# A change to a kernel

A Trainium2 kernel in raw Bass. Each change is traced through the code before it is run; then its result is given, and at the end why.

## The inputs

From the reference program:

~~~python
kernel_name = 'mk_conv_preact_d4_conv_nhwc256_r2_0079f7'
~~~

The reference program's inputs, by name, type and shape:

~~~text
x: float32 [4, 96, 96, 128]
L0_conv_W_qkv: float32 [128, 384]
L0_conv_b_qkv: float32 [384]
L0_conv_W_proj: float32 [128, 128]
L0_conv_b_proj: float32 [128]
L1_conv_w: float32 [3, 3, 4, 128]
L1_conv_b: float32 [128]
L1_conv_gamma: float32 [128]
L1_conv_beta: float32 [128]
L2_conv_w1: float32 [1, 1, 128, 32]
L2_conv_b1: float32 [1, 1, 1, 32]
L2_conv_w2: float32 [3, 3, 128, 32]
L2_conv_b2: float32 [1, 1, 1, 32]
L2_conv_w3: float32 [1, 1, 128, 1]
L2_conv_b3: float32 [1, 1, 1, 1]
L3_conv_w1: float32 [1, 1, 128, 32]
L3_conv_b1: float32 [1, 1, 1, 32]
L3_conv_w2: float32 [3, 3, 128, 32]
L3_conv_b2: float32 [1, 1, 1, 32]
L3_conv_w3: float32 [1, 1, 128, 1]
L3_conv_b3: float32 [1, 1, 1, 1]
~~~

## The kernel

This version passes the check below. Parts that the changes do not touch are left out, as marked.

~~~python
from contextlib import ExitStack
import numpy as np
import concourse.bass as bass
from concourse import mybir
F32 = mybir.dt.float32
F32R = mybir.dt.float32r
ALU = mybir.AluOpType
ACT = mybir.ActivationFunctionType
AX = mybir.AxisListType
P = 128
SIDE = 96
IMG = SIDE * SIDE
BANK = 512
HEADS, HD, WIN = 8, 16, 64
QUAD = 4 * WIN
# ... lines 16 to 19 left out
TR = 4
TILE = TR * SIDE
TILES = IMG // TILE
PITCH = SIDE + 2
# ... lines 24 to 31 left out
    rows, own = np.arange(OUT_P), np.arange(2 * P - CB)
# ... lines 33 to 50 left out
def wait(eng, sem, n):
    if not isinstance(n, int) or n > 0:
        eng.wait_ge(sem, n)
class Chain:
    def __init__(self, eng, sem):
        self.eng, self.sem, self.n = eng, sem, 0
# ... lines 57 to 60 left out
class Shared:
# ... lines 62 to 70 left out
        self.bank = [self.psum[:, i, :] for i in range(8)]
    def sb(self, ctx, name, shape, dt=F32):
        return ctx.enter_context(self.nc.sbuf_tensor(name, shape, dt))
    def sem(self, name):
        self.sems.append(self.nc.alloc_semaphore(name=name))
        return self.sems[-1]
# ... lines 77 to 82 left out
def split_product(nc, out, w_hi, w_lo, x_hi, x_lo, start=True, stop=True):
    nc.tensor.matmul(out, w_hi, x_hi, start=start, stop=False)
    nc.tensor.matmul(out, w_hi, x_lo, start=False, stop=False)
    return nc.tensor.matmul(out, w_lo, x_hi, start=False, stop=stop)
def as_f32(ap):
    return ap.bitcast(F32)
# ... lines 89 to 100 left out
        block = ctx.enter_context(nc.Block())
        @block.sync
        def _(sp):
            sp.dma_start(sh.const[:, :], const_dram).then_inc(const_in, 16)
            with sp.Fori(0, rounds) as g:
                for i in range(LOAD_RING):
                    sp.wait_ge(turned, g * CHUNKS + 2 * i + 2)
                    sp.dma_start(raw[:, i], x_v[:, i, :, bass.ds(g, 1), :].rearrange("p t g c -> p (t g) c"))\
                        .then_inc(raw_in[i], 16)
# ... lines 110 to 125 left out
        def _(act):
            act.sem_inc(kept, CHUNKS)
            with act.Fori(0, rounds) as g:
                for n in range(CHUNKS):
                    chunk = g * CHUNKS + n
                    act.wait_ge(turned, chunk + 1 + CHUNKS)
                    nc.scalar.activation(sh.x[:, bass.ds(chunk * BANK, BANK)], sh.bank[n][:, :],
                                         ACT.Copy).then_inc(kept, 1)
        @block.vector
        def _(dve):
            with dve.Fori(0, rounds) as g:
                for n in range(CHUNKS):
                    chunk = g * CHUNKS + n
                    dve.wait_ge(kept, chunk + 1 + CHUNKS)
                    nc.vector.bn_stats(sh.stats[:, bass.ds(chunk * 6, 6)],
                                       sh.x[:, bass.ds(chunk * BANK, BANK)]).then_inc(counted, 1)
# ... lines 142 to 149 left out
def group_norm_stage(sh, tag, chunks, centre_only=False):
# ... lines 151 to 154 left out
        chain, asked, rooted = sh.sem(f"{tag}_chain"), sh.sem(f"{tag}_asked"), sh.sem(f"{tag}_rooted")
# ... lines 156 to 158 left out
        block = ctx.enter_context(nc.Block())
        @block.tensor
        def _(pe):
            pe.wait_ge(to_average, 1)
            nc.tensor.matmul(mean_ps, gavg, t3[:, :], start=True, stop=True).then_inc(averaged, 1)
            pe.wait_ge(to_average, 2)
            nc.tensor.matmul(var_ps, gavg, t2[:, :], start=True, stop=True).then_inc(averaged, 1)
        @block.scalar
        def _(act):
            act.wait_ge(asked, 1)
            nc.scalar.activation(t2[:, :], t1[:, :], ACT.Sqrt).then_inc(rooted, 1)
# ... lines 170 to 195 left out
        self.first = b == r == 0
# ... lines 197 to 205 left out
def attention_stage(sh, w_dram, b_dram, tables_dram, x_rows):
    nc, B = sh.nc, sh.images
    with ExitStack() as ctx:
# ... lines 209 to 212 left out
        bias = sh.sb(ctx, "at_bias", [P, 6])
# ... lines 214 to 225 left out
        top = [sh.sb(ctx, f"at_top{p}", [P, HEADS]) for p in range(2)]
# ... lines 227 to 247 left out
        block = ctx.enter_context(nc.Block())
# ... lines 249 to 254 left out
            def spread(q, i):
                sp.wait_ge(s["k_r"], q + 1)
                if not is_prologue(q):
                    sp.wait_ge(s["scores"], q - 1)
                for h in range(HEADS):
                    sp.dma_start(k_bd[i][HD * h:HD * (h + 1), h % (HEADS // 2), :],
                                 k_r[i][HD * h:HD * (h + 1), :]).then_inc(kbd_in[i], 16)
# ... lines 262 to 400 left out
        def _(dve):
# ... lines 402 to 407 left out
            dve.sem_inc(s["shifted"], 2)
# ... lines 409 to 418 left out
            def step(n, j, row):
                i = j % 2
                dve.wait_ge(s["scores"], n + 1)
                for p in range(2):
                    src = ps_s[:, :, QUAD * p:QUAD * (p + 1)].rearrange("p b (h m) -> p b h m", m=WIN)
                    out = prob[i][p][:, :, :].rearrange("p (b h) m -> p b h m", b=2)
                    split = [P, 2, HEADS // 2, WIN]
                    dve.wait_ge(s["turned"], n * 2 + p + 1)
                    if row.masked:
                        table = tables[:, T_LIM:T_LIM + WIN].unsqueeze(1).unsqueeze(1).broadcast_to(split)
                        nc.vector.tensor_tensor(out, src, table, ALU.min).then_inc(s["limited"], 1)
                        src = out
# ... lines 431 to 462 left out
        def _(pe):
# ... lines 464 to 470 left out
            def project_in(q, i):
# ... lines 472 to 475 left out
                for m in (2, 3, 0, 1):
                    out = (ps_q, ps_k)[m // 2][:, m % 2 * QUAD:(m % 2 + 1) * QUAD]
                    cols = slice(m * P, (m + 1) * P)
# ... lines 479 to 556 left out
FIT = 6
SPAN = FIT + 2
CB = 16
BLOCKS_C = P // CB
GROUPS = SIDE // FIT
HALF = GROUPS // 2
ROW_AT = (0, 1, 7, 2, 3, 4, 5, 6)
OUT_P = FIT * CB
# ... lines 565 to 567 left out
def row_copy(sh, x_rows, b, n):
    image = sh.x[:, b * IMG:(b + 1) * IMG].rearrange("p (r c) -> p r c", c=SIDE)
    r = ROW_AT[n] if n < SPAN else (0, SPAN - 1)[n - SPAN]
    g0, g1 = (1 if r == 0 else 0), (GROUPS - 1 if r == SPAN - 1 else GROUPS)
    top = FIT * g0 - 1 + r
    if n >= SPAN:
        g0, g1, top = (0, 1, 0) if r == 0 else (GROUPS - 1, GROUPS, SIDE - 1)
    return (x_rows[b, ROW_AT.index(r), :, g0:g1, :], image[:, top:top + FIT * (g1 - g0 - 1) + 1:FIT, :])
def conv1_stage(sh, w_dram, b_dram, x_rows, y_dram):
# ... lines 577 to 580 left out
    with ExitStack() as ctx:
        w_hi = sh.sb(ctx, "c1_w_hi", [P, BLOCKS_C, 3, OUT_P], F32R)
        w_lo = sh.sb(ctx, "c1_w_lo", [P, BLOCKS_C, 3, OUT_P], F32R)
        bias = sh.sb(ctx, "c1_bias", [OUT_P, BLOCKS_C])
# ... lines 585 to 593 left out
        s = {n: sh.sem(f"c1_{n}") for n in (
            "w_in", "b_in", "gathered", "w_hi", "w_lo", "chain", "picked", "spread", "tables", "zeroed", "padded", "hi", "lo",
            "conv", "y_kept", "counted")}
        x_in, y_out = ([sh.sem(f"c1_{n}{i}") for i in range(2)] for n in ("x_in", "y_out"))
# ... lines 598 to 602 left out
        block = ctx.enter_context(nc.Block())
        @block.sync
        def _(sp):
            sp.dma_start(w, w_dram).then_inc(s["w_in"], 16)
            sp.dma_start(bias[:, :], b_dram).then_inc(s["b_in"], 16)
            def load(u):
                if u >= units:
                    return
                b, cb = where(u)
                if u >= 2:
                    sp.wait_ge(s["lo"], 2 * (u - 1))
                if u == (B - 1) * BLOCKS_C:
                    sp.wait_ge(s["gathered"], 16 * ROW_COPIES)
# ... lines 616 to 628 stand in the diff
                             y[0:OUT_P, u % 2, :, :].rearrange("p g x -> p (g x)")).then_inc(y_out[u % 2], 16)
            for i in range(2):
                sp.wait_ge(y_out[i], 16 * (units // 2))
        @block.gpsimd
        def _(pool):
            nc.gpsimd.memset(as_f32(ring_hi[:, :, :, :]), 0.0)
            nc.gpsimd.memset(as_f32(ring_lo[:, :, :, :]), 0.0).then_inc(s["zeroed"], 1)
            pool.wait_ge(s["zeroed"], 1)
            pool.wait_ge(s["tables"], 1)
            for u in range(units):
                pool.wait_ge(x_in[u % 2], 16 * (u // 2 + 1))
                for n, (r, g) in enumerate(((0, 0), (SPAN - 1, GROUPS - 1))):
                    part = slice(CB * ROW_AT.index(r), CB * (ROW_AT.index(r) + 1))
                    wait(pool, s["padded"], 2 * u + n)
# ... lines 643 to 645 left out
        def _(act):
            act.wait_ge(s["w_in"], 16)
            for cb in range(BLOCKS_C):
                nc.scalar.activation(w_hi[:, cb], w[:, cb], ACT.Copy).then_inc(s["w_hi"], 1)
# ... lines 650 to 652 left out
            def hi(h):
# ... lines 654 to 660 left out
                nc.scalar.activation(ring_hi[:, h % C1_RING, :, 1:1 + SIDE],
                                     raw[:, u % 2, h % 2 * HALF:(h % 2 + 1) * HALF, :], ACT.Identity,
                                     bias=minus[:, column(u)]).then_inc(s["hi"], 1)
            def keep_y(t):
# ... lines 665 to 672 left out
                nc.scalar.activation(y[0:OUT_P, u % 2, g:g + 4, :],
                                     sh.bank[t % C1_BANKS][0:OUT_P, 0:TILE].rearrange("p (g c) -> p g c", c=SIDE),
                                     ACT.Identity, scale=scale[0:OUT_P, column(u)],
                                     bias=bias[:, cb:cb + 1]).then_inc(s["y_kept"], 1)
# ... lines 677 to 683 left out
        def _(dve):
# ... lines 685 to 696 left out
            def lo(h):
# ... lines 698 to 720 left out
        def _(pe):
# ... lines 722 to 743 left out
def batch_norm_stage(sh, gb_dram, y_dram, x_dram):
# ... lines 745 to 750 left out
    with ExitStack() as ctx:
# ... lines 752 to 762 left out
        block = ctx.enter_context(nc.Block())
# ... lines 764 to 773 left out
        def _(sp):
            sp.dma_start(gb[:, :], gb_dram).then_inc(s["gb_in"], 16)
            def load(m):
                if m < halves:
                    g = m % 2 * APPLY_G
                    sp.dma_start(y[:, m % 3], y_dram[m // 2, :, :, g:g + APPLY_G, :]).then_inc(y_in[m % 3], 16)
# ... lines 780 to 788 left out
        def _(pe):
            pe.wait_ge(s["chain"], BLOCKS_C + 1)
            nc.tensor.matmul(mean_ps, sh.const[0:OUT_P, C_SAME:C_SAME + OUT_P], mean[:, :], start=True,
                             stop=True).then_inc(s["averaged"], 1)
            pe.wait_ge(s["chain"], BLOCKS_C + 5)
            for cb in range(BLOCKS_C):
                at = C_OWN + P - CB - CB * cb
                last = nc.tensor.matmul(total_ps, sh.const[0:OUT_P, at:at + P], both[:, cb, :],
                                        start=cb == 0, stop=cb == BLOCKS_C - 1)
            last.then_inc(s["averaged"], 1)
        @block.gpsimd
        def _(pool):
            for n in range(chunks):
                if by_pool(n):
                    pool.wait_ge(s["relu"], n + 1)
                    nc.gpsimd.tensor_tensor(rows_of(n), rows_of(n), y[:, n // FIT % 3, n % FIT, :, :], ALU.add)\
                        .then_inc(s["by_pool"], 1)
        @block.scalar
        def _(act):
            act.wait_ge(s["asked"], 1)
            nc.scalar.activation(t2[:, :], t1[:, :], ACT.Sqrt).then_inc(s["rooted"], 1)
            act.wait_ge(s["ready"], 1)
            for n in range(chunks):
                m = n // FIT
                act.wait_ge(y_in[m % 3], 16 * (m // 3 + 1))
                yt = y[:, m % 3, n % FIT, :, :]
                nc.scalar.activation(yt, yt, ACT.Relu, scale=scale[:, 0:1], bias=shift[:, 0:1]).then_inc(s["relu"], 1)
        @block.vector
        def _(dve):
# ... lines 818 to 835 left out
            nc.vector.tensor_tensor(shift[:, :], gb[:, 1:2], t1[:, :], ALU.subtract).then_inc(s["ready"], 1)
            for n in range(chunks):
                if not by_pool(n):
                    dve.wait_ge(s["relu"], n + 1)
                    nc.vector.tensor_tensor(rows_of(n), rows_of(n), y[:, n // FIT % 3, n % FIT, :, :], ALU.add)\
                        .then_inc(s["by_dve"], 1)
                if n % FIT == FIT - 1:
                    m = n // FIT
                    added(dve, m)
# ... lines 845 to 852 stand in the diff
IMG_STRIPS = TILES // STRIP_T
# ... lines 854 to 868 stand in the diff
    nc = sh.nc
    strips = sh.images * IMG_STRIPS
    tiles = strips * STRIP_T
    with ExitStack() as ctx:
        def sb(name, shape, dt=F32):
# ... lines 874 to 911 stand in the diff
                nc.tensor.transpose(sh.bank[0][0:32, 0:P], w[:, W_1:W_1 + 32],
                                    sh.const[:, C_ID:C_ID + P]).then_inc(s["pe_chain"], 1)
# ... lines 914 to 923 stand in the diff
                nc.tensor.matmul(bias_ps, m1[:, :], sh.gshift[:, 0:sh.images], start=True,
                                 stop=True).then_inc(s["pe_chain"], 1)
            @block.vector
            def _(dve):
# ... lines 928 to 942 stand in the diff
                    link(nc.vector.tensor_scalar(m1_f[:, b, :], m1[:, :], sh.gscale[:, b:b + 1], None, ALU.mult))
                link(nc.vector.tensor_copy(m1_hi[:, :, :], m1_f[:, :, :]))
                link(nc.vector.tensor_tensor(m1_lo[:, :, :], m1_f[:, :, :], as_f32(m1_hi[:, :, :]), ALU.subtract))
                dve.wait_ge(s["pe_chain"], 6)
                link(nc.vector.tensor_scalar(bias1[:, :], bias_ps, c1[:, 0:1], None, ALU.add))
# ... lines 948 to 957 left out
                link(nc.vector.tensor_tensor_scan(d2[:, :], d0[:, :], d1[:, :], w[:, W_B3:W_B3 + 1],
                                                  ALU.mult, ALU.add))
                link(nc.vector.tensor_tensor(d2[:, :], d2[:, :], sh.const[:, C_ID:C_ID + P], ALU.mult))
                link(nc.vector.reduce_sum(c3[:, :], d2[:, :], AX.X))
                link(nc.vector.tensor_scalar(scale1[:, :], sh.gscale[:, 0:sh.images], 1.0, None, ALU.add))
# ... lines 963 to 987 stand in the diff
        result = sh.stats[:, 0:TILE]
        inner = slice(1, 1 + SIDE)
        def grid(ap):
            return ap.rearrange("p (g c) -> p g c", c=SIDE)
        def acc(k):
            return ps_z[k % Z_BANKS][:, 0:TILE]
        def first(k):
            return k % IMG_STRIPS == 0
        def final(k):
            return k % IMG_STRIPS == IMG_STRIPS - 1
        def image(k):
            return slice(k // IMG_STRIPS, k // IMG_STRIPS + 1)
# ... lines 1000 to 1020 stand in the diff
            return 0 <= t < tiles
        steps = range(-2, strips + 6)
        block = ctx.enter_context(nc.Block())
        @block.sync
        def _(sp):
            def load(k):
                if has(k):
                    if k >= X_RING:
                        sp.wait_ge(x_out[(k - X_RING) % 2], 16 * ((k - X_RING) // 2 + 1))
                    sp.dma_start(x[:, k % X_RING, :], x_dram[:, k * STRIP:(k + 1) * STRIP]).then_inc(x_in[k % 3], 16)
            def turn(k, q):
                if has(k):
                    sp.wait_ge(relu[q], k + 1)
                    if k >= ROWS_RING:
                        sp.wait_ge(s["f"], STRIP_T * (k - ROWS_RING + 1))
# ... lines 1036 to 1049 stand in the diff
                        sp.wait_ge(s["updated"], STRIP_T * (k + 1))
                        sp.dma_start(x_dram[:, k * STRIP:(k + 1) * STRIP], x[:, k % X_RING, :])\
# ... lines 1052 to 1058 left out
            load(1)
            for k in steps:
                turn(k - 5, 3)
                if k >= 0:
# ... lines 1063 to 1077 stand in the diff
                    pool.wait_ge(s["x_hi"], t + 1)
                    wait(pool, s["s1"], t - 1)
                    nc.gpsimd.tensor_tensor(x_lo[t % 2][:, :], x_tile(t), as_f32(x_hi[t % 2][:, :]),
                                            ALU.subtract).then_inc(s["x_lo"], 1)
                    pool.wait_ge(s["x_lo"], t + 1)
# ... lines 1083 to 1113 stand in the diff
                    if t % STRIP_T == 0:
                        act.wait_ge(x_in[k % 3], 16 * (k // 3 + 1))
                    wait(act, s["s1"], t - 1)
                    wait(act, s["x_lo"], t - 1)
                    nc.scalar.activation(x_hi[t % 2][:, :], x_tile(t), ACT.Copy).then_inc(s["x_hi"], 1)
            def keep_a(t):
                if not has_tile(t):
# ... lines 1121 to 1140 stand in the diff
                        done = k - R_RING[q]
# ... lines 1142 to 1195 stand in the diff
                dve.wait_ge(s["f"], u + 1)
                dve.wait_ge(s["x_scaled"], u + 1)
                if out_dram is None:
                    xt = x_tile(u)
                    nc.vector.tensor_tensor(xt, xt, ps_f, ALU.add).then_inc(s["updated"], 1)
                    dve.wait_ge(s["updated"], u + 1)
                    nc.vector.bn_stats(sh.stats[:, u * 6:(u + 1) * 6], xt).then_inc(s["counted"], 1)
                else:
                    wait(dve, s["out_turned"], u)
                    nc.vector.tensor_tensor(result, x_tile(u), ps_f, ALU.add).then_inc(s["updated"], 1)
            def keep_out(u):
# ... lines 1207 to 1288 stand in the diff
                if out_dram is not None and has_tile(u):
                    pe.wait_ge(s["updated"], u + 1)
                    wait(pe, s["out_kept"], u)
                    for q in range(TILE // P):
# ... lines 1293 to 1295 left out
                t = at + TILE_LEAD
# ... lines 1297 to 1303 stand in the diff
                u = at - TURN_LAG
                if has_tile(u):
                    k, i = u // STRIP_T, u % STRIP_T * TR
# ... lines 1307 to 1309 left out
                    wait(pe, s["updated"], u)
                    nc.tensor.matmul(grid(ps_f), m3[:, :], rows[:, k % ROWS_RING, i:i + TR, :], start=True,
                                     stop=True).then_inc(s["f"], 1)
# ... lines 1313 to 1322 stand in the diff
                fold(k - 4, 2)
                mix(at + 3)
def program(nc, x, const, at_w, at_b, at_tables, c1_w, c1_b, bn, w2, w3, out):
    images = x.shape[0] // IMG
    with ExitStack() as ctx:
        sh = Shared(nc, ctx, images)
        y = nc.dram_tensor("y", [images, P, FIT, GROUPS, SIDE], F32, kind="Internal").ap()
        x_rows = nc.dram_tensor("x_rows", [images, SPAN, P, GROUPS, SIDE], F32, kind="Internal").ap()
# ... lines 1331 to 1346 left out
def row_taps(w):
    w = np.asarray(w).reshape(3, 3, 4, BLOCKS_C, CB // 4, 4)
    out = np.zeros((SPAN, CB // 4, 4, BLOCKS_C, 3, FIT, CB // 4, 4), np.float32)
    for at, r in enumerate(ROW_AT):
        for i in range(FIT):
            if 0 <= r - i <= 2:
# ... lines 1353 to 1374 stand in the diff
    out[:, W_1:W_1B] = w1
    out[:32, W_1B:W_B1] = w1.reshape(4, 32, 32).transpose(1, 0, 2).reshape(32, P)
    out[:32, W_B1] = b1.reshape(32)
    out[:, W_B2] = np.tile(b2.reshape(32), 4)
# ... lines 1379 to 1385 stand in the diff
    from concourse.bass_utils import run_bass_kernel_spmd
    x = np.asarray(inputs["x"])
    images = x.shape[0]
    wq, bq = np.asarray(inputs["L0_conv_W_qkv"]), np.asarray(inputs["L0_conv_b_qkv"])
# ... lines 1390 to 1396 left out
    arrays = {
# ... lines 1398 to 1403 left out
        "c1_b": np.tile(np.asarray(inputs["L1_conv_b"]).reshape(BLOCKS_C, CB).T, (FIT, 1)),
# ... lines 1405 to 1410 left out
    args = [nc.dram_tensor(k, v.shape, F32, kind="ExternalInput").ap() for k, v in arrays.items()]
    args.append(nc.dram_tensor("out", arrays["in_x"].shape, F32, kind="ExternalOutput").ap())
# ... lines 1413 to 1415 left out
~~~

## The check

Each version is built for the chip and then run in the instruction-level simulator with its race detector on. The run must end, and the outputs must be finite and agree with the reference within bounds. A version can fail by a data race, a semaphore race, a deadlock, NaN or inf, wrong values, a read of memory that it has not written, or a refusal by the build. The simulator fills memory that was never written with NaN and refuses most reads of bytes that still belong to an earlier tile.

## Change 1, to the kernel above

~~~diff
--- before.py
+++ after.py
@@ -616,13 +616,13 @@
                 sp.dma_start(raw[:, u % 2, :, :].rearrange("p g c -> p (g c)"),
                              x_rows[b, :, CB * cb:CB * (cb + 1)].rearrange("r c g x -> r c (g x)"))\
                     .then_inc(x_in[u % 2], 16)
-            load(0)
-            load(1)
+            for u in range(3):
+                load(u)
             for u in range(units):
+                load(u + 3)
                 if u < ROW_COPIES:
                     to, source = row_copy(sh, x_rows, B - 1, u)
                     sp.dma_start(to, source).then_inc(s["gathered"], 16)
-                load(u + 2)
                 b, cb = where(u)
                 sp.wait_ge(s["y_kept"], 4 * (u + 1))
                 sp.dma_start(y_dram[b, CB * cb:CB * (cb + 1)].rearrange("c i g x -> i c (g x)"),
@@ -845,8 +845,8 @@
                     for t in range(m * per_half, (m + 1) * per_half):
                         nc.vector.bn_stats(sh.stats[:, t * 6:(t + 1) * 6],
                                            sh.x[:, t * TILE:(t + 1) * TILE]).then_inc(s["counted"], 1)
-W_1, W_1B, W_B1, W_B2, W_3R, W_3C, W_B3, W_E, W_D, W_H, W_END = (
-    0, 32, 160, 161, 162, 290, 291, 292, 1156, 2308, 3460)
+W_1, W_1B, W_B1, W_B2, W_3R, W_3C, W_B3, W_SMALL = 0, 32, 160, 161, 162, 290, 291, 292
+W_E, W_D, W_END = W_SMALL, W_SMALL + 9 * 32, W_SMALL + 9 * 32 + 9 * P
 STRIP_T = 4
 STRIP = STRIP_T * TILE
 STRIP_ROWS = STRIP_T * TR
@@ -854,15 +854,14 @@
 BLOCKS = 4
 Z_BANKS = 5
 X_RING = 9
-A_RING = 2
-A_F = 8
+A_RING = 3
+GROUP_RING = 3 * STRIP_T
 OLD_RING = (2, 3, 4)
 R_RING = (5, 3, 3, 2)
 ROWS_RING = 2
 TURN_LAG = 22
 TILE_LEAD = 5
-STENCIL = [(i, dx) for i in (0, 1, 2, 3, -1, 4) for dx in range(3)]
-PARTS = (STENCIL[:4], STENCIL[4:11], STENCIL[11:])
+TAPS = [(dy, dx) for dy in (0, -1, 1) for dx in range(3)]
 def block_rows(i):
     return slice(32 * i, 32 * (i + 1))
 def stack_stage(sh, tag, w_dram, x_dram, out_dram=None):
@@ -874,38 +873,35 @@
             return sh.sb(ctx, f"{tag}_{name}", shape, dt)
         m1_hi, m1_lo = sb("m1_hi", [P, sh.images, P], F32R), sb("m1_lo", [P, sh.images, P], F32R)
         m3 = sb("m3", [P, P])
-        e_hi, e_lo = sb("e_hi", [P, 3, 9 * 32], F32R), sb("e_lo", [P, 3, 9 * 32], F32R)
-        d_hi, d_lo = sb("d_hi", [P, 3, 3, P], F32R), sb("d_lo", [P, 3, 3, P], F32R)
-        h_hi, h_lo = sb("h_hi", [P, 3, 3, P], F32R), sb("h_lo", [P, 3, 3, P], F32R)
+        taps = sb("taps", [P, W_END - W_SMALL])
+        e = taps[:, 0:W_D - W_E].rearrange("p (y x m) -> p y x m", y=3, x=3)
+        d = taps[:, W_D - W_E:W_END - W_E].rearrange("p (i x m) -> p i x m", i=3, x=3)
         b2, bias1, scale1, shift3 = sb("b2", [P, 1]), *(sb(n, [P, sh.images]) for n in ("bias1", "scale1", "shift3"))
         zero = sb("zero", [P, SIDE])
         s = {n: sh.sem(f"{tag}_{n}") for n in (
-            "w_in", "chain", "pe_chain", "split", "z_zeroed", "a_zeroed", "x_hi", "x_lo", "s1", "a_hi", "a_lo",
+            "w_in", "taps_in", "chain", "pe_chain", "grids_zeroed", "a_zeroed", "x_hi", "x_lo", "s1", "a",
             "top", "bottom", "z", "f", "x_scaled", "updated", "counted")}
-        conv, delta_f, delta_hi, delta_lo, next_hi, next_lo, prev_hi, prev_lo = (
+        conv, delta, lower, upper, shifted, old_kept = (
             [sh.sem(f"{tag}_{n}{i}") for i in range(3)] for n in (
-                "conv", "delta_f", "delta_hi", "delta_lo", "next_hi", "next_lo", "prev_hi", "prev_lo"))
+                "conv", "delta", "lower", "upper", "shifted", "old_kept"))
         relu = [sh.sem(f"{tag}_relu{q}") for q in range(BLOCKS)]
         x_in = [sh.sem(f"{tag}_x_in{i}") for i in range(3)]
         x_out = [sh.sem(f"{tag}_x_out{i}") for i in range(2)]
-        old_in = [[sh.sem(f"{tag}_old{q}_in{i}") for i in range(2)] for q in range(3)]
         rows_in = [[sh.sem(f"{tag}_rows{q}_in{i}") for i in range(2)] for q in range(BLOCKS)]
         if out_dram is not None:
             s.update({n: sh.sem(f"{tag}_{n}") for n in ("out_turned", "out_kept")})
         with ExitStack() as prep:
-            w = sh.sb(prep, f"{tag}_w", [P, W_END])
-            d = sh.sb(prep, f"{tag}_d", [32, 4, P + 1])
+            w = sh.sb(prep, f"{tag}_w", [P, W_SMALL])
+            dm = sh.sb(prep, f"{tag}_dm", [32, 4, P + 1])
             d0, d1, d2, m1 = (sh.sb(prep, f"{tag}_d{i}", [P, P]) for i in range(4))
             m1_f = sh.sb(prep, f"{tag}_m1_f", [P, sh.images, P])
             c1, c3 = sh.sb(prep, f"{tag}_c1", [P, 1]), sh.sb(prep, f"{tag}_c3", [P, 1])
             bias_ps = sh.bank[5][:, 0:sh.images]
-            weights = [(hi, lo, w[:, at:at + n].rearrange("p (i t m) -> p i t m", i=3, t=3))
-                       for hi, lo, at, n in ((d_hi, d_lo, W_D, 9 * P), (h_hi, h_lo, W_H, 9 * P))]
-            weights.append((e_hi, e_lo, w[:, W_E:W_E + 27 * 32].rearrange("p (t m) -> p t m", t=3)))
             block = prep.enter_context(nc.Block())
             @block.sync
             def _(sp):
-                sp.dma_start(w[:, :], w_dram).then_inc(s["w_in"], 16)
+                sp.dma_start(w[:, :], w_dram[:, 0:W_SMALL]).then_inc(s["w_in"], 16)
+                sp.dma_start(taps[:, :], w_dram[:, W_SMALL:W_END]).then_inc(s["taps_in"], 16)
             @block.tensor
             def _(pe):
                 pe.wait_ge(s["w_in"], 16)
@@ -914,10 +910,10 @@
                 for i in range(3):
                     pe.wait_ge(s["chain"], 2 + 2 * i)
                     nc.tensor.matmul(sh.bank[1 + i][0:32, 0:P + 1], w[0:32, W_1B + 32 * i:W_1B + 32 * (i + 1)],
-                                     d[:, i, :], start=True, stop=True).then_inc(s["pe_chain"], 1)
+                                     dm[:, i, :], start=True, stop=True).then_inc(s["pe_chain"], 1)
                 pe.wait_ge(s["chain"], 8)
                 for i in range(4):
-                    last = nc.tensor.transpose(sh.bank[4][:, 32 * i:32 * (i + 1)], d[:, i, 0:P],
+                    last = nc.tensor.transpose(sh.bank[4][:, 32 * i:32 * (i + 1)], dm[:, i, 0:P],
                                                sh.const[0:32, C_ID:C_ID + 32])
                 last.then_inc(s["pe_chain"], 1)
                 pe.wait_ge(s["chain"], 13)
@@ -928,15 +924,15 @@
                 link = Chain(dve, s["chain"])
                 dve.wait_ge(s["w_in"], 16)
                 dve.wait_ge(s["pe_chain"], 1)
-                link(nc.vector.tensor_copy(d[:, 0, 0:P], sh.bank[0][0:32, 0:P]))
-                link(nc.vector.tensor_copy(d[:, 0, P:P + 1], w[0:32, W_B1:W_B1 + 1]))
+                link(nc.vector.tensor_copy(dm[:, 0, 0:P], sh.bank[0][0:32, 0:P]))
+                link(nc.vector.tensor_copy(dm[:, 0, P:P + 1], w[0:32, W_B1:W_B1 + 1]))
                 for i in range(3):
                     dve.wait_ge(s["pe_chain"], 2 + i)
-                    link(nc.vector.tensor_tensor(d[:, i + 1, :], d[:, i, :], sh.bank[1 + i][0:32, 0:P + 1], ALU.add))
+                    link(nc.vector.tensor_tensor(dm[:, i + 1, :], dm[:, i, :], sh.bank[1 + i][0:32, 0:P + 1], ALU.add))
                     own = slice(32 * i, 32 * (i + 1))
-                    link(nc.vector.tensor_tensor(d[:, i + 1, own], d[:, i + 1, own], d[:, 0, own], ALU.subtract))
+                    link(nc.vector.tensor_tensor(dm[:, i + 1, own], dm[:, i + 1, own], dm[:, 0, own], ALU.subtract))
                 for i in range(4):
-                    link(nc.vector.tensor_copy(c1[32 * i:32 * (i + 1), :], d[:, i, P:P + 1]))
+                    link(nc.vector.tensor_copy(c1[32 * i:32 * (i + 1), :], dm[:, i, P:P + 1]))
                 dve.wait_ge(s["pe_chain"], 5)
                 link(nc.vector.tensor_copy(m1[:, :], sh.bank[4][:, 0:P]))
                 for b in range(sh.images):
@@ -963,25 +959,11 @@
                 link(nc.vector.tensor_scalar(shift3[:, :], sh.gshift[:, 0:sh.images], c3[:, 0:1], None, ALU.add))
                 link(nc.vector.tensor_copy(b2[:, :], w[:, W_B2:W_B2 + 1]))
                 link(nc.vector.memset(zero[:, :], 0.0))
-                dve.wait_ge(s["split"], 1)
-                for hi, lo, src in weights:
-                    link(nc.vector.tensor_tensor(lo[:], src, as_f32(hi[:]), ALU.subtract))
-                for i in (1, 2):
-                    link(nc.vector.memset(as_f32(h_lo[block_rows(i), :, :, :]), 0.0))
-            @block.scalar
-            def _(act):
-                act.wait_ge(s["w_in"], 16)
-                for hi, lo, src in weights:
-                    last = nc.scalar.activation(hi[:], src, ACT.Copy)
-                last.then_inc(s["split"], 1)
         x = sb("x", [P, X_RING, STRIP])
         x_hi, x_lo = ([sb(f"x_{n}{i}", [P, TILE], F32R) for i in range(2)] for n in ("hi", "lo"))
-        a_f = sb("a_f", [P, A_F // STRIP_T, STRIP_ROWS, SIDE])
-        a_hi, a_lo = (sb(f"ring_a_{n}", [P, A_RING, STRIP_ROWS + 2, PITCH], F32R) for n in ("hi", "lo"))
+        a = sb("a", [P, A_RING, STRIP_ROWS + 2, PITCH])
         old = [sb(f"old{q}", [P, OLD_RING[q], TILE]) for q in range(3)]
-        delta = sb("delta", [P, 2, TILE])
-        z_hi, z_lo = ([sb(f"ring_z{i}_{n}", [P, 2 * STRIP_T, PITCH], F32R) for i in range(3)] for n in ("hi", "lo"))
-        edge = [sb(f"edge{i}", [P, 2, STRIP_T, PITCH], F32R) for i in range(3)]
+        above, below = ([sb(f"{n}{i}", [P, GROUP_RING, PITCH]) for i in range(3)] for n in ("above", "below"))
         r = [sb(f"r{q}", [P, R_RING[q], TILE]) for q in range(BLOCKS)]
         rows = sb("rows", [P, ROWS_RING, STRIP_ROWS, SIDE])
         ps_z, ps_a, ps_f, ps_out = sh.bank[0:Z_BANKS], sh.bank[5][:, 0:TILE], sh.bank[6][:, 0:TILE], sh.bank[7][:, 0:TILE]
@@ -1000,21 +982,16 @@
         def x_tile(t):
             return x[:, t // STRIP_T % X_RING, t % STRIP_T * TILE:(t % STRIP_T + 1) * TILE]
         def groups(k):
-            return STRIP_T * (k % 2), STRIP_T * (k % 2) + STRIP_T
-        def neighbours(k):
-            lo, hi = groups(k)
-            up = [] if first(k) else [((k - 1) % 2, slice(0, STRIP_T - 1), slice(groups(k - 1)[0] + 1, groups(k - 1)[1])),
-                                      ((k - 1) % 2, slice(STRIP_T - 1, STRIP_T), slice(lo, lo + 1))]
-            if not first(k) and k % 2:
-                up = [((k - 1) % 2, slice(0, STRIP_T), slice(1, STRIP_T + 1))]
-            if final(k):
-                up += [(k % 2, slice(0, STRIP_T - 1), slice(lo + 1, hi)), (k % 2, slice(STRIP_T - 1, STRIP_T), None)]
-            if k % 2:
-                down = [(1, slice(0, STRIP_T), slice(lo - 1, hi - 1))]
-            else:
-                before = None if first(k) else slice(2 * STRIP_T - 1, 2 * STRIP_T)
-                down = [(0, slice(1, STRIP_T), slice(lo, hi - 1)), (0, slice(0, 1), before)]
-            return up, down
+            base = STRIP_T * k % GROUP_RING
+            return slice(base, base + STRIP_T)
+        def pieces(g0, g1, by):
+            out = []
+            while g0 < g1:
+                n = min(g1 - g0, GROUP_RING - g0 % GROUP_RING, GROUP_RING - (g0 + by) % GROUP_RING)
+                at, to = g0 % GROUP_RING, (g0 + by) % GROUP_RING
+                out.append((slice(to, to + n), slice(at, at + n)))
+                g0 += n
+            return out
         def has(k):
             return 0 <= k < strips
         def has_tile(t):
@@ -1036,14 +1013,6 @@
                     for i in range(BLOCKS):
                         sp.dma_start(rows[block_rows(q), k % ROWS_RING, i::TR, :],
                                      grid(r[q][block_rows(i), k % R_RING[q], :])).then_inc(rows_in[q][k % 2], 16)
-            def keep_old(k, q):
-                if has(k):
-                    sp.wait_ge(s["a_hi"], STRIP_T * (k + 1))
-                    if k >= OLD_RING[q]:
-                        sp.wait_ge(delta_f[q], k - OLD_RING[q] + 1)
-                    for i in range(BLOCKS):
-                        sp.dma_start(grid(old[q][block_rows(i), k % OLD_RING[q], :]),
-                                     a_f[block_rows(q), k % 2, i::TR, :]).then_inc(old_in[q][k % 2], 16)
             def store(k):
                 if has(k):
                     if out_dram is None:
@@ -1063,15 +1032,12 @@
                     load(k + 2)
                 for q in (1, 0, 2):
                     turn(k - 4, q)
-                for q in range(3):
-                    keep_old(k + 1, q)
                 store(k - 6)
             for i in range(2):
                 sp.wait_ge(x_out[i], 16 * ((strips + 1 - i) // 2))
         @block.gpsimd
         def _(pool):
-            nc.gpsimd.memset(as_f32(a_hi[:]), 0.0)
-            nc.gpsimd.memset(as_f32(a_lo[:]), 0.0).then_inc(s["a_zeroed"], 1)
+            nc.gpsimd.memset(a[:], 0.0).then_inc(s["a_zeroed"], 1)
             pool.wait_ge(s["a_zeroed"], 1)
             def low_x(t):
                 if has_tile(t):
@@ -1083,31 +1049,27 @@
                     at = image(t // STRIP_T)
                     nc.gpsimd.tensor_scalar(x_tile(t), x_tile(t), scale1[:, at], shift3[:, at], ALU.mult,
                                             ALU.add).then_inc(s["x_scaled"], 1)
-            def halo(k, row, src, edge_of_image, signal):
-                wait(pool, s["z"], k - 1)
-                for ring in (a_hi, a_lo):
-                    out = ring[:, k % A_RING, row, :]
-                    if edge_of_image:
-                        last = nc.gpsimd.memset(as_f32(out), 0.0)
-                    else:
-                        last = nc.gpsimd.tensor_copy(out, as_f32(ring[:, (k + 1) % A_RING, src, :]))
-                last.then_inc(s[signal], 1)
+            def halo(k, row, of, src, edge_of_image, signal):
+                wait(pool, s["z"], k - A_RING + 1)
+                out = a[:, k % A_RING, row, :]
+                if edge_of_image:
+                    nc.gpsimd.memset(out, 0.0).then_inc(s[signal], 1)
+                else:
+                    nc.gpsimd.tensor_copy(out, a[:, of % A_RING, src, :]).then_inc(s[signal], 1)
             for k in steps:
                 for p in range(STRIP_T):
                     if p == 0 and has(k):
                         if not final(k):
-                            pool.wait_ge(s["a_hi"], STRIP_T * (k + 1) + 1)
-                            pool.wait_ge(s["a_lo"], STRIP_T * (k + 1) + 1)
-                        halo(k, STRIP_ROWS + 1, 1, final(k), "bottom")
+                            pool.wait_ge(s["a"], STRIP_T * (k + 1) + 1)
+                        halo(k, STRIP_ROWS + 1, k + 1, 1, final(k), "bottom")
                     low_x(STRIP_T * k + p + TILE_LEAD + 1)
                     if p == 3 and has(k + 2):
-                        pool.wait_ge(s["a_hi"], STRIP_T * (k + 2))
-                        pool.wait_ge(s["a_lo"], STRIP_T * (k + 2))
-                        halo(k + 2, 0, STRIP_ROWS, first(k + 2), "top")
+                        pool.wait_ge(s["a"], STRIP_T * (k + 2))
+                        halo(k + 2, 0, k + 1, STRIP_ROWS, first(k + 2), "top")
         @block.scalar
         def _(act):
             act.wait_ge(s["a_zeroed"], 1)
-            act.wait_ge(s["z_zeroed"], 1)
+            act.wait_ge(s["grids_zeroed"], 1)
             def high_x(t):
                 if has_tile(t):
                     k = t // STRIP_T
@@ -1121,20 +1083,16 @@
                     return
                 k, at = t // STRIP_T, t % STRIP_T * TR
                 act.wait_ge(s["s1"], t + 1)
-                if t % STRIP_T == 0 and k >= 2:
-                    act.wait_ge(s["z"], k - 1)
-                    act.wait_ge(s["top"], k)
-                    for q in range(3):
-                        act.wait_ge(old_in[q][k % 2], 64 * (k // 2))
-                wait(act, s["a_lo"], t - A_F + 1)
-                bias = bias1[:, image(k)]
-                nc.scalar.activation(a_f[:, k % 2, at:at + TR, :], grid(ps_a), ACT.Relu, bias=bias)
-                nc.scalar.activation(a_hi[:, k % A_RING, 1 + at:1 + at + TR, inner], grid(ps_a), ACT.Relu,
-                                     bias=bias).then_inc(s["a_hi"], 1)
+                if t % STRIP_T == 0 and k >= A_RING:
+                    act.wait_ge(s["z"], k - A_RING + 1)
+                    act.wait_ge(s["top"], k - A_RING + 2)
+                    act.wait_ge(old_kept[2], k - A_RING + 1)
+                nc.scalar.activation(a[:, k % A_RING, 1 + at:1 + at + TR, inner], grid(ps_a), ACT.Relu,
+                                     bias=bias1[:, image(k)]).then_inc(s["a"], 1)
             def keep_r(k, q):
                 if has(k):
                     if q < 3:
-                        act.wait_ge(delta_f[q], k + 1)
+                        act.wait_ge(delta[q], k + 1)
                     else:
                         act.wait_ge(conv[2], k + 1)
                     if k >= R_RING[q]:
@@ -1142,54 +1100,45 @@
                         act.wait_ge(rows_in[q][done % 2], 64 * (done // 2 + 1))
                     nc.scalar.activation(r[q][:, k % R_RING[q], :], acc(k), ACT.Relu,
                                          bias=b2[:, 0:1]).then_inc(relu[q], 1)
-            def high_delta(k, i, e):
+            def spread(k, i):
                 if not has(k):
                     return
-                act.wait_ge(delta_f[i], k + 1)
+                act.wait_ge(delta[i], k + 1)
                 wait(act, conv[i], k - 1)
-                wait(act, prev_hi[i], k)
-                lo, hi = groups(k)
-                nc.scalar.activation(z_hi[i][:, lo:hi, inner], grid(delta[:, e % 2, :]), ACT.Copy)\
-                    .then_inc(delta_hi[i], 1)
-                act.wait_ge(delta_hi[i], k + 1)
-                up, down = neighbours(k)
-                for to, rows_, signal in ((up, block_rows(0), next_hi[i]), (down, block_rows(3), prev_hi[i])):
-                    for n, (slot, at, src) in enumerate(to):
-                        from_ = zero[rows_, :].unsqueeze(1) if src is None else as_f32(z_hi[i][rows_, src, inner])
-                        last = nc.scalar.activation(edge[i][rows_, slot, at, inner], from_, ACT.Copy)
-                        if at.stop == STRIP_T and to is up or to is down and n == len(to) - 1:
-                            last.then_inc(signal, 1)
+                nc.scalar.activation(above[i][0:96, groups(k), inner], below[i][0:96, groups(k), inner], ACT.Copy)\
+                    .then_inc(lower[i], 1)
+                to_next = pieces(STRIP_T * k, STRIP_T * (k + 1) - int(final(k)), 1)
+                for to, at in to_next:
+                    last = nc.scalar.activation(above[i][96:128, to, inner], below[i][96:128, at, inner], ACT.Copy)
+                if final(k):
+                    to = STRIP_T * (k + 1) % GROUP_RING
+                    last = nc.scalar.activation(above[i][96:128, to, inner], zero[96:128, :], ACT.Copy)
+                last.then_inc(upper[i], 1)
             for k in steps:
-                for p in range(STRIP_T):
-                    at = STRIP_T * k + p
-                    if p == 1:
-                        high_delta(k - 2, 1, 3 * k)
-                        keep_r(k - 2, 1)
-                    if p == 2:
-                        high_delta(k - 3, 2, 3 * k + 1)
-                        keep_r(k - 3, 2)
-                    if p == 3:
-                        high_delta(k, 0, 3 * k + 2)
-                        keep_r(k, 0)
-                        keep_r(k - 4, 3)
-                    keep_a(at + TILE_LEAD)
-                    high_x(at + TILE_LEAD + 1)
+                at = STRIP_T * k
+                spread(k - 2, 1)
+                keep_a(at + TILE_LEAD)
+                high_x(at + TILE_LEAD + 1)
+                keep_r(k - 2, 1)
+                keep_a(at + TILE_LEAD + 1)
+                high_x(at + TILE_LEAD + 2)
+                spread(k - 3, 2)
+                keep_a(at + TILE_LEAD + 2)
+                high_x(at + TILE_LEAD + 3)
+                keep_r(k - 3, 2)
+                spread(k, 0)
+                keep_r(k, 0)
+                keep_r(k - 4, 3)
+                keep_a(at + TILE_LEAD + 3)
+                high_x(at + TILE_LEAD + 4)
         @block.vector
         def _(dve):
             for i in range(3):
-                nc.vector.memset(as_f32(z_hi[i][:]), 0.0)
-                nc.vector.memset(as_f32(z_lo[i][:]), 0.0)
-                last = nc.vector.memset(as_f32(edge[i][:]), 0.0)
-            last.then_inc(s["z_zeroed"], 1)
-            dve.wait_ge(s["z_zeroed"], 1)
+                nc.vector.memset(above[i][:], 0.0)
+                last = nc.vector.memset(below[i][:], 0.0)
+            last.then_inc(s["grids_zeroed"], 1)
+            dve.wait_ge(s["grids_zeroed"], 1)
             dve.wait_ge(s["a_zeroed"], 1)
-            def low_a(t):
-                if has_tile(t):
-                    k, at = t // STRIP_T, t % STRIP_T * TR
-                    dve.wait_ge(s["a_hi"], t + 1)
-                    to = (slice(None), k % A_RING, slice(1 + at, 1 + at + TR), inner)
-                    nc.vector.tensor_tensor(a_lo[to], a_f[:, k % 2, at:at + TR, :], as_f32(a_hi[:])[to],
-                                            ALU.subtract).then_inc(s["a_lo"], 1)
             def update(u):
                 if not has_tile(u):
                     return
@@ -1207,82 +1156,92 @@
                 if out_dram is not None and has_tile(u):
                     dve.wait_ge(s["out_turned"], u + 1)
                     nc.vector.tensor_copy(x_tile(u), ps_out).then_inc(s["out_kept"], 1)
-            def low_delta(k, i, e):
+            def keep_old(k, q, parts):
+                if not has(k):
+                    return
+                dve.wait_ge(s["a"], STRIP_T * (k + 1))
+                wait(dve, delta[q], k - OLD_RING[q] + 1)
+                for i in parts:
+                    last = nc.vector.tensor_copy(grid(old[q][block_rows(i), k % OLD_RING[q], :]),
+                                                 a[block_rows(q), k % A_RING, 1 + i:1 + i + 3 * TR + 1:TR, inner])
+                if parts[-1] == BLOCKS - 1:
+                    last.then_inc(old_kept[q], 1)
+            def find_delta(k, i):
                 if not has(k):
                     return
                 if i:
                     dve.wait_ge(conv[i - 1], k + 1)
                 else:
                     dve.wait_ge(s["z"], k + 1)
-                dve.wait_ge(old_in[i][k % 2], 64 * (k // 2 + 1))
-                nc.vector.scalar_tensor_tensor(delta[:, e % 2, :], acc(k), b2[:, 0:1], old[i][:, k % OLD_RING[i], :],
-                                               ALU.add, ALU.subtract).then_inc(delta_f[i], 1)
-                lo, hi = groups(k)
-                wait(dve, prev_lo[i], k)
-                dve.wait_ge(delta_hi[i], k + 1)
-                dve.wait_ge(delta_f[i], k + 1)
-                nc.vector.tensor_tensor(z_lo[i][:, lo:hi, inner], grid(delta[:, e % 2, :]),
-                                        as_f32(z_hi[i][:, lo:hi, inner]), ALU.subtract).then_inc(delta_lo[i], 1)
-                dve.wait_ge(delta_lo[i], k + 1)
-                up, down = neighbours(k)
-                for to, of, into, signal in ((up, 0, 1, next_lo[i]), (down, 3, 2, prev_lo[i])):
-                    for n, (slot, at, src) in enumerate(to):
-                        from_ = zero[block_rows(of), :].unsqueeze(1) if src is None else \
-                            as_f32(z_lo[i][block_rows(of), src, inner])
-                        last = nc.vector.tensor_copy(edge[i][block_rows(into), slot, at, inner], from_)
-                        if at.stop == STRIP_T and to is up or to is down and n == len(to) - 1:
-                            last.then_inc(signal, 1)
+                wait(dve, conv[i], k - 2)
+                dve.wait_ge(old_kept[i], k + 1)
+                nc.vector.scalar_tensor_tensor(below[i][:, groups(k), inner], grid(acc(k)), b2[:, 0:1],
+                                               grid(old[i][:, k % OLD_RING[i], :]), ALU.add, ALU.subtract)\
+                    .then_inc(delta[i], 1)
+            def shift_below(k, i):
+                if not has(k):
+                    return
+                dve.wait_ge(lower[i], k + 1)
+                for to, at in pieces(STRIP_T * k + int(first(k)), STRIP_T * (k + 1), -1):
+                    last = nc.vector.tensor_copy(below[i][0:32, to, inner], above[i][0:32, at, inner])
+                if final(k):
+                    last = nc.vector.tensor_copy(below[i][0:32, groups(k).stop - 1, inner], zero[0:32, :])
+                last.then_inc(shifted[i], 1)
             for k in steps:
-                for p in range(STRIP_T):
-                    at = STRIP_T * k + p
-                    if p == 1:
-                        low_delta(k - 2, 1, 3 * k)
-                    if p == 2:
-                        low_delta(k - 3, 2, 3 * k + 1)
-                    if p == 3:
-                        low_delta(k, 0, 3 * k + 2)
-                    low_a(at + TILE_LEAD)
-                    update(at - TURN_LAG)
-                    keep_out(at - TURN_LAG - 1)
+                at = STRIP_T * k - TURN_LAG
+                find_delta(k - 2, 1)
+                keep_old(k, 0, (0, 1))
+                shift_below(k - 2, 1)
+                keep_old(k, 0, (2, 3))
+                update(at)
+                keep_out(at - 1)
+                keep_old(k, 1, (0, 1))
+                update(at + 1)
+                keep_out(at)
+                find_delta(k - 3, 2)
+                keep_old(k, 1, (2, 3))
+                shift_below(k - 3, 2)
+                update(at + 2)
+                keep_out(at + 1)
+                keep_old(k, 2, (0, 1))
+                find_delta(k, 0)
+                keep_old(k, 2, (2, 3))
+                shift_below(k, 0)
+                update(at + 3)
+                keep_out(at + 2)
         @block.tensor
         def _(pe):
+            pe.wait_ge(s["taps_in"], 16)
             def dense(k, part):
                 if not has(k):
                     return
                 if part == 0:
-                    pe.wait_ge(s["a_lo"], STRIP_T * (k + 1))
-                    pe.wait_ge(s["top"], k + 1)
+                    pe.wait_ge(s["a"], STRIP_T * (k + 1))
                     if k >= Z_BANKS:
                         pe.wait_ge(relu[3], k - Z_BANKS + 1)
+                if part == 1:
+                    pe.wait_ge(s["top"], k + 1)
                 if part == 2:
                     pe.wait_ge(s["bottom"], k + 1)
-                for i, dx in PARTS[part]:
-                    lhs = slice(32 * (4 - i), 32 * (4 - i) + P)
-                    at = (slice(None), k % A_RING, slice(1 + i, 1 + i + 3 * TR + 1, TR), slice(dx, dx + SIDE))
-                    last = split_product(nc, grid(acc(k)), e_hi[:, dx, lhs], e_lo[:, dx, lhs], a_hi[at], a_lo[at],
-                                         start=(i, dx) == STENCIL[0], stop=(i, dx) == STENCIL[-1])
+                for dy, dx in TAPS[3 * part:3 * part + 3]:
+                    for c in range(BLOCKS):
+                        rows_ = slice(1 + c + dy, 1 + c + dy + 3 * TR + 1, TR)
+                        last = nc.tensor.matmul(grid(acc(k)[block_rows(c), :]), e[:, dy + 1, dx, :],
+                                                a[:, k % A_RING, rows_, dx:dx + SIDE], start=(dy, dx) == TAPS[0],
+                                                stop=(dy, dx) == TAPS[-1], skip_group_check=True)
                 if part == 2:
                     last.then_inc(s["z"], 1)
             def fold(k, i):
                 if not has(k):
                     return
-                pe.wait_ge(delta_lo[i], k + 1)
+                pe.wait_ge(upper[i], k + 1)
+                pe.wait_ge(shifted[i], k + 1 if final(k) else k + 2)
                 pe.wait_ge(relu[i], k + 1)
-                lo, hi = groups(k)
-                out = grid(acc(k))
                 for dx in range(3):
-                    cols = slice(dx, dx + SIDE)
-                    for weight, value in ((d_hi, z_hi), (d_hi, z_lo), (d_lo, z_hi)):
-                        nc.tensor.matmul(out, weight[:, i, dx, :], value[i][:, lo:hi, cols], start=False,
-                                         stop=False, skip_group_check=True)
-                pe.wait_ge(next_hi[i], k + 1)
-                pe.wait_ge(next_lo[i], k + 1)
-                pe.wait_ge(prev_hi[i], k + 1)
-                pe.wait_ge(prev_lo[i], k + 1)
-                for dx in range(3):
-                    for weight in (h_hi, h_lo):
-                        last = nc.tensor.matmul(out, weight[:, i, dx, :], edge[i][:, k % 2, :, dx:dx + SIDE],
-                                                start=False, stop=dx == 2 and weight is h_lo, skip_group_check=True)
+                    for part, of in ((slice(0, 64), above), (slice(64, 128), below)):
+                        last = nc.tensor.matmul(grid(acc(k)[part, :]), d[:, i, dx, part],
+                                                of[i][:, groups(k), dx:dx + SIDE], start=False, stop=dx == 2,
+                                                skip_group_check=True)
                 last.then_inc(conv[i], 1)
             def mix(at):
                 u = at - TURN_LAG - 1
@@ -1297,7 +1256,7 @@
                 if has_tile(t):
                     pe.wait_ge(s["x_hi"], t + 1)
                     pe.wait_ge(s["x_lo"], t + 1)
-                    wait(pe, s["a_hi"], t)
+                    wait(pe, s["a"], t)
                     b = t // TILES
                     split_product(nc, ps_a, m1_hi[:, b, :], m1_lo[:, b, :], x_hi[t % 2][:, :],
                                   x_lo[t % 2][:, :]).then_inc(s["s1"], 1)
@@ -1313,10 +1272,10 @@
             for k in steps:
                 at = STRIP_T * k
                 dense(k, 0)
+                fold(k - 2, 0)
                 mix(at)
-                fold(k - 2, 0)
+                dense(k, 1)
                 mix(at + 1)
-                dense(k, 1)
                 fold(k - 3, 1)
                 mix(at + 2)
                 dense(k, 2)
@@ -1353,22 +1312,16 @@
                 for group in range(CB // 4):
                     out[at, group, :, :, :, i, group] = w[r - i, :, :, :, group].transpose(1, 2, 0, 3)
     return out.reshape(P, BLOCKS_C, 3, OUT_P)
-def shifted_taps(w2):
+def block_taps(w2):
     w2 = w2.reshape(3, 3, 4, 32, 32)
-    e = np.zeros((P, 3, 9, 32), np.float32)
+    e = w2.transpose(2, 3, 0, 1, 4).reshape(P, 9 * 32)
     d = np.zeros((4, 32, 3, 3, 4, 32), np.float32)
-    h = np.zeros((4, 32, 3, 3, 4, 32), np.float32)
-    for dy in (-1, 0, 1):
-        e[:, :, 4 - dy] = w2[1 + dy].transpose(1, 2, 0, 3).reshape(P, 3, 32)
-        taps = w2[1 + dy, :, :3].transpose(2, 1, 0, 3)
-        for i in range(4):
-            if 0 <= i + dy < 4:
-                d[i + dy, :, :, :, i] = taps
-        if dy:
-            to = 3 if dy == 1 else 0
-            for i in (0, 1) if dy == 1 else (2, 3):
-                h[i, :, :, :, to] = taps
-    return e.reshape(P, -1), d.reshape(P, -1), h.reshape(P, -1)
+    for c in range(4):
+        row = (0, 1, 2, -1) if c < 2 else (4, 1, 2, 3)
+        for block in range(4):
+            if abs(row[block] - c) <= 1:
+                d[block, :, :, :, c] = w2[row[block] - c + 1, :, :3].transpose(2, 1, 0, 3)
+    return e, d.reshape(P, -1)
 def pack_stack(w1, b1, w2, b2, w3, b3):
     out = np.zeros((P, W_END), np.float32)
     w1, w3 = w1.reshape(P, 32), w3.reshape(P)
@@ -1379,7 +1332,7 @@
     out[:, W_3R:W_3C] = w3[None]
     out[:, W_3C] = w3
     out[:, W_B3] = b3.reshape(1)
-    out[:, W_E:W_D], out[:, W_D:W_H], out[:, W_H:W_END] = shifted_taps(w2)
+    out[:, W_E:W_D], out[:, W_D:W_END] = block_taps(w2)
     return out
 def kernel(**inputs):
     import concourse.bacc as bacc
~~~

### Trace

1. Hunks in order.
 - conv1 SP: three loads up front, then `load(u + 3)` before the row copy. Touches `raw`, `x_in`, `lo`, `gathered`.
 - Constants: `A_RING` 3, `GROUP_RING` 12, `TAPS` replaces `STENCIL`, W_ offsets.
 - Stack setup: `taps` F32 with views `e` and `d`, new `taps_in`, `d` renamed `dm`, ACT prep block removed.
 - Buffers: `a` [P,3,18,98], `above`/`below` [P,12,98] x3 replace a_f/a_hi/a_lo/delta/z/edge.
 - `groups` and `pieces` replace `neighbours`.
 - SP `keep_old` moves to DVE; Pool halo works on one ring.
 - ACT: `keep_a`, `spread`. DVE: `find_delta`, `shift_below`, `keep_old`. PE: `dense`, `fold` in F32 on partition slices.
 - PE order: `fold(k-2,0)` before `mix(at)`, `dense(k,1)` before `mix(at+1)`. Host: `block_taps`.

2. conv1. Can `load(u+3)` block the store it needs? It waits `lo >= 2*(u+2)`, units 0..u+1. Unit u+1 writes y slot (u+1)%2, whose earlier user u-1 was stored in trip u-1, and its raw load was issued earlier. The exact ACT/DVE interleave is left out, but no printed wait closes a cycle. Raw slot (u+3)%2 was last used by unit u+1, which the wait covers.
 The `gathered` wait is reached in trip (B-1)*8-3. `row_copy` takes n up to 9, so ten copies are expected. The old code reached it in trip (B-1)*8-2; with B=2 that is trip 6 after seven copies, fewer than the eight row planes alone, so the passing version implies B>=3. The new trip is then at least 13, after all ten copies.

3. Space. Removed: a_f 12288, a_hi/lo 28224, delta 3072, z 18816, edge 9408, e/d/h 25344 = 97152 bytes per partition. Added: taps 5760, a 21168, above/below 28224 = 55152. The total shrinks. `w` and `dm` die with prep; `taps` belongs to the outer stack and survives. PE waits `taps_in` >= 16 before any use, and 288+1152 = 1440 columns fit `W_END - W_SMALL`.

4. Dense geometry. Block c reads rows 1+c+dy plus 0,4,8,12. The maximum is 5+12 = 17 of 18 rows. Part 0 has dy=0 and touches rows 1..16 only, so no halo is needed; part 1 (dy=-1) waits `top`, part 2 (dy=1) waits `bottom`. Four `start` matmuls hit one bank at partitions 0, 32, 64 and 96. Does one clear another's bits? The Trainium skill's PSUM page makes the zero region the bank times the quadrants written; each has M=32, one quadrant. They are different column tiles with full K, not different row tiles. Operands are F32 on both sides and the output is 4x96 = 384 columns in one bank.

5. Fold geometry. `above` holds rows (0,1,2,-1), `below` (4,1,2,3), as `block_taps` says. c=0 needs -1,0,1; c=1 needs 0,1,2; c=2 needs 1,2,3; c=3 needs 2,3,4. All are present, and the index `row-c+1` is the tap. The transpose (2,1,0,3) gives (in, layer, kx, out), matching `d`.

6. `pieces`. k=2, by 1: g=8 gives n=3 (8:11 to 9:12), then g=11 goes to 0. k=3, by -1: g=12 goes to 11 (n=1), then 13..15 go to 0:3. k=0 first: 1:4 go to 0:3. k=5 final: 8:11 go to 9:12 and zero goes to above slot 0, which strip 6 needs as its row -1; below slot 11 gets zero. IMG_STRIPS=6 keeps the last strip final, so `fold` never waits for a missing shift.

7. Is `above`/`below` reuse ordered? `find_delta(k)` overwrites slot k%3 after `conv[i] >= k-2`, meaning fold k-3, which itself waited `upper` and `shifted`. `spread(k)` also writes the first group of strip k+1, the slot of k-2; it waits `conv >= k-1`, fold k-2 done. `shift_below(k)` writes group 4k-1 of `below[0:32]`, which `spread(k-1)` read. `lower >= k+1` comes from a later instruction on ACT, strict FIFO by the VectorE/ScalarE queue statement in the skill. Fold k-1 waits `shifted >= k+1`, so it reads after the write. `shift_below(k)` reads `above[0:32]`; `spread(k+3)` waits fold k+1, whose `shifted` wait covers that read.

8. The `a` ring. `keep_a` of strip k waits z>=k-2 (dense k-3), top>=k-1 (the copy of strip k-3's row 16 into k-2) and old_kept[2]>=k-2. The old copies for q=0,1 precede q=2 on DVE. The bottom copy from strip k-3 preceded dense k-3's neighbour k-4, also before that z. Pool's top halo for k+2 waits a>=4(k+2) and z>=k; the bottom for k waits a>=4(k+1)+1. Pads are zeroed before ACT starts.

9. Old ring on DVE. `keep_old` copies rows 1+i+{0,4,8,12} into block i, matching the delta layout. `find_delta` waits `old_kept[i] >= k+1`, issued earlier: same step for i=0, two and three steps earlier for 1 and 2. Reuse waits such as delta[2]>=k-3 are met by step k-1. `find_delta` has one PSUM and one SBUF tensor input, so the different-quadrant hang clause does not apply.

10. Deadlock at a middle step k.
 - PE `fold(k-2,0)` needs `shifted[0] >= k`, the last shift of DVE step k-1, which needs `spread(k-1,0)` and z>=k: earlier.
 - mix(4k) gives s1 4k+6; ACT first needs delta[1] from conv[0]>=k-1, already issued.
 - `fold(k-3,1)` needs `shift_below(k-2,1)`, before any update on DVE.
 - `find_delta(k-3,2)` sits after update(4k-22) and update(4k-21), served by mix(4k) and mix(4k+1), then needs fold(k-3,1).
 - ACT reaches `spread(k-3,2)` after keep_a(4k+6), served by mix(4k+1).
 - `fold(k-4,2)` needs that spread and `shift_below(k-3,2)`; update(4k-20) comes after it on DVE and is served by mix(4k+2).
 - mix(4k+3) needs keep_a(4k+7) and high_x(4k+8), both before `keep_a(4k+8)`. `spread(k,0)` needs z>=k+1, reached in dense(k,2), ahead of mix(4k+3).
 No cycle. Startup at k=-2 and -1 only runs tiles and halos; the first top waits for 0. SP's turn/load/store order is unchanged.

11. PSUM. `keep_r` waits `delta[q]`, so ACT and DVE do not read a bank together; `fold(k,i)` waits `relu[i] >= k+1`. dense(k,0) reuses the bank after relu[3]>=k-4, strip k-5. Later folds accumulate with `start=False` on bits set by dense.

12. Weighing. No fault found. The riskiest access is `spread` writing `above[96:128]` into the next strip's slot, closed by `wait(act, conv[i], k - 1)`; next is `fold` reading `below[0:32]`, closed by `shifted >= k + 2`. Residual doubt is in left-out lines of prep and conv1. Forecast: the version should pass.

Verdict before the run: it passes the check (chance of passing: 84 in 100).

### Result

The version failed with a semaphore race.

~~~text
SemaphoreRace: Activation (I-26623) waits for semaphore $144 l2_x_in0 >= 16, which can be met by SP (I-25345) (incremented it to 16) and also by SP (I-25351) (incremented it to 48): on hardware the wait may pass after either.
~~~

## Trying a fix

Activation's wait for `l2_x_in0` >= 16 is `high_x` waiting for strip 0. SP's I-25345 raised the count to 16 and fits `load(0)`; I-25351 raised it to 48 and fits `load(6)`, since strips 0, 3 and 6 share `x_in[0]`. Strips below `X_RING` = 9 wait for nothing in `load`. Before the change, SP's `keep_old(k, q)` in step k-1 waited for `a_hi` >= 4(k+1), which put `load(k + 2)` behind ACT's earlier `x_in` waits. Moving `keep_old` to DVE removed that wait, so SP reaches `load(6)` before its first `turn` waits. Later turns lag too far to restore the order. Each load needs proof that ACT passed the wait for strip k-3; `x_hi` of that strip's first tile gives it, without returning the copies to SP.

~~~diff
--- before.py
+++ after.py
@@ -1005,4 +1005,6 @@
                     if k >= X_RING:
                         sp.wait_ge(x_out[(k - X_RING) % 2], 16 * ((k - X_RING) // 2 + 1))
+                    if k >= len(x_in):
+                        sp.wait_ge(s["x_hi"], STRIP_T * (k - len(x_in)) + 1)
                     sp.dma_start(x[:, k % X_RING, :], x_dram[:, k * STRIP:(k + 1) * STRIP]).then_inc(x_in[k % 3], 16)
             def turn(k, q):
~~~

ACT increments `x_hi` only after its `x_in` wait, so every later increment of that semaphore is ordered behind it, in both uses of the stage. `load(k + 2)` now waits for tile 4(k-1), which ACT reaches in step k-3; the loads and turns needed there precede SP step k, and the old wait was stricter, so a deadlock is unlikely. No space is added. The remaining risk is another order lost with `keep_old`, or a second fault hidden behind this message. Chance of passing: 82 in 100.

The patched version passed the check.

The run confirms that the wait on `x_hi` removes the race; the patched version was not run on a chip. It cures the fault. It gives up the unthrottled start of loads 3 to 6. "Later turns lag too far to restore the order" is false: from `load(7)`, the preceding `turn(k - 5, 2)` implies `keep_r` in ACT step k-2, after `high_x(4k)`, so the wait adds no order there. "Each load needs proof that ACT passed the wait for strip k-3" is too strict: an order after the increments which that wait counted would also do.

## Why change 1 failed

An increment that a wait for at least a count did not count, and by which that wait could also be met, must be ordered after that wait, or after the increments that the wait counted. Loads 3 to 6 followed neither, and `keep_old`'s wait had supplied the first order. The Trainium skill's DMA page warns that two DMAs in flight on one semaphore can fill a count early, so a chip could read stale bytes of strip 0 (not run).

The trace in hindsight. Step 10 closed SP with "SP's turn/load/store order is unchanged." Order was checked, waits were not. Step 1 recorded that `keep_old` "moves to DVE", but no step listed the lost `sp.wait_ge(s["a_hi"], STRIP_T * (k + 1))` or asked what else it ordered. Step 9 followed the moved copies on DVE only.

Running SP by hand through steps 0 to 4 would have shown it, since `turn(0, q)` comes after `load(6)`. Step 12 then placed its doubt in left-out lines, although the deciding lines were printed.

To carry over. When a block with waits leaves a queue that raises counted semaphores, run that queue's remaining loop from the start. Check that each increment that a wait does not count is still ordered after that wait, or after the increments that the wait counts.
